# Cross-attention with residual, then a top-two mixture-of-experts layer

A Trainium2 kernel in raw Bass, and a series of changes to it. Each change is traced through the code, then its result is given.

The kernel walks over pairs of 128-row tiles in steps of eight slots, with the steps from -1 to 3 and the last five unrolled and a `Fori` loop between them. In a step the tensor engine does the attention of the current pair, prepares the next pair and runs routing, experts and combine for earlier pairs through three shared PSUM banks. Weights arrive by DMA in staging areas `raw[n]`, from which `act` writes a rounded high part and `dve` or `pool` the remainder, so that products keep more precision. The staging areas are views of `scratch`, `ebias` and `later`, which serve afterwards as work buffers such as `x1`, `xb` and `outb`. Every engine has its own queue, and counted semaphores such as `w_in[n]`, `w_hi`, `w_lo_dve` and `w_lo_pool` order the queues against each other.

## The inputs

The reference program's inputs, by name, type and shape:

~~~text
x: float32 [64, 128, 256]
ctx_768: float32 [64, 128, 192]
L0_xattn_Wq: float32 [256, 1024]
L0_xattn_Wkv: float32 [192, 2048]
L0_xattn_Wproj: float32 [1024, 256]
L0_xattn_bproj: float32 [256]
L0_ffn_gate_w: float32 [8, 256]
L0_ffn_expert_w: float32 [8, 256, 256]
L0_ffn_expert_b: float32 [8, 256]
L0_ffn_combine_w: float32 [256, 256]
~~~

## The kernel

This version passes the check below. Parts that the changes do not touch are left out, as marked.

~~~python
from contextlib import ExitStack
import concourse.bass as bass
from concourse import mybir
P = 128
F32 = mybir.dt.float32
F32R = mybir.dt.float32r
U32 = mybir.dt.uint32
ALU = mybir.AluOpType
ACT = mybir.ActivationFunctionType
AX_X = mybir.AxisListType.X
HALF = 64
HEAD_PAIRS = 8
SLOTS = HEAD_PAIRS
EPS = 1e-5
JOBS = [
    (0, "mid", "combine", 0, -3),
    (0, "late", "expert", 3, -2),
    (1, "mid", "value", 2, 0),
    (1, "late", "expert", 4, -2),
    (2, "mid", "value", 3, 0),
    (2, "late", "expert", 5, -2),
    (3, "mid", "turn_x1", 0, -1),
# ... lines 23 to 34 left out
BANKS = 3
PER_PAIR = {"expert": 8, "value": 4, "turn_x": 1, "turn_x1": 1, "gate": 1, "turn_gate": 1,
            "turn_mixed": 1, "combine": 1}
def plus(j, n):
    return j + n if n else j
def nth(j, per, k):
    return plus(j * per if per != 1 else j, k + 1)
def exists(j, pairs):
    return not isinstance(j, int) or 0 <= j < pairs
def wait(eng, sem, count):
    if not isinstance(count, int) or count > 0:
        eng.wait_ge(sem, count)
def steps(eng, pairs, step):
    for i in (-1, 0, 1, 2, 3):
        step(i, i % 2)
    with eng.Fori(4, pairs - 3, 2) as i:
        step(i, 0)
        step(i + 1, 1)
    for i in (pairs - 2, pairs - 1, pairs, pairs + 1, pairs + 2):
        step(i, i % 2)
def xattn_moe_kernel(nc, x, ctxT, wq, wkv, wkv_rest, wproj, bproj, gateT, expertT, expert_b, combineT, out):
    pairs = x.shape[0] // (2 * P)
    C = x.shape[1]
    D = wq.shape[1]
    E = gateT.shape[1]
# ... lines 60 to 62 left out
    with ExitStack() as stack:
        def sb(name, shape, dt=F32):
            return stack.enter_context(nc.sbuf_tensor(name, shape, dt))
        def sem(name):
            return stack.enter_context(nc.semaphore(name))
        def hilo(name, shape):
            return [sb(name + "_hi", shape, F32R), sb(name + "_lo", shape, F32R)]
        wq_s = hilo("wq_s", [P, 2, D])
        wkv0_s = hilo("wkv0_s", [P, 2 * D])
        wkvr_s = hilo("wkvr_s", [P, 2 * D])
# ... lines 73 to 79 left out
        ident = sb("ident", [P, P])
        minus_half = sb("minus_half", [P, 2])
        eps = sb("eps", [P, 2])
        expert_no = sb("expert_no", [P, E])
# ... lines 84 to 92 left out
        o_s = [hilo(f"o_s{b}", [P, 2, P]) for b in range(2)]
        later = sb("later", [P, 4, 2 * C])
        x1, xb, outb = (lambda y: (y[0:2], y[2], y[3]))([later[:, n, :].rearrange("p (t c) -> p t c", t=2)
                                                       for n in range(4)])
        x1T = [hilo(f"x1T{b}", [P, 2, N2]) for b in range(2)]
        mT_s = hilo("mT_s", [P, 2, N2])
        gate_s = sb("gate_s", [P, N2])
        scratch = sb("scratch", [P, 2, 2048])
        z = [scratch[:, 0, 0:512], scratch[:, 0, 512:1024]]
        th = [scratch[:, 0, 1024:1536], scratch[:, 0, 1536:2048]]
        acc = scratch[:, 1, 0:512]
        weighted = scratch[:, 1, 512:1024]
        mixed = scratch[:, 1, 1024:1536].rearrange("p (t c) -> p t c", t=2)
        xn2 = scratch[:, 1, 1536:2048].rearrange("p (t c) -> p t c", t=2)
        stats = [sb(f"stats{n}", [P, 2, 6]) for n in (1, 2)]
        mv = [sb(f"mv{n}", [P, 2, 2]) for n in (1, 2)]
# ... lines 109 to 116 left out
        top_atf = sb("top_atf", [P, 2, 2])
        neg_top = sb("neg_top", [P, 2])
        gate_exp = sb("gate_exp", [P, 2, 8])
        gate_sum = sb("gate_sum", [P, 2])
# ... lines 121 to 124 left out
        qk_ps = stack.enter_context(nc.psum_tensor("qk_ps", [P, 512], F32))
        s_ps = stack.enter_context(nc.psum_tensor("s_ps", [P, 512], F32))
        pT_ps = stack.enter_context(nc.psum_tensor("pT_ps", [P, 512], F32))
        o_ps = stack.enter_context(nc.psum_tensor("o_ps", [P, 512], F32))
        proj_ps = stack.enter_context(nc.psum_tensor("proj_ps", [P, 512], F32))
        gen_ps = [stack.enter_context(nc.psum_tensor(f"gen_ps{b}", [P, 512], F32)) for b in range(BANKS)]
        x_in, c_in, xres_in, gate_in, bias_in, out_stored = (
            sem(n) for n in ("x_in", "c_in", "xres_in", "gate_in", "bias_in", "out_stored"))
        w_in = [sem(f"w_in{n}") for n in range(7)]
        const_a, const_b, zeroed = sem("const_a"), sem("const_b"), sem("zeroed")
        w_hi, w_lo_dve, w_lo_pool, gate_w_ready = (
            sem(n) for n in ("w_hi", "w_lo_dve", "w_lo_pool", "gate_w_ready"))
        qk_made, s_made, pT_made, o_made, proj_made = (
            sem(n) for n in ("qk_made", "s_made", "pT_made", "o_made", "proj_made"))
        made = {k: sem("made_" + k) for k in PER_PAIR}
        qk_hi, exp_done, pT_hi, o_hi, ctx_hi, tanh_done, tanh_plus, gate_exp_done = (
            sem(n) for n in ("qk_hi", "exp_done", "pT_hi", "o_hi", "ctx_hi", "tanh_done", "tanh_plus", "gate_exp_done"))
        hi_of = {k: sem("hi_" + k) for k in ("value", "turn_x", "turn_x1", "turn_mixed")}
        qk_lo, max_done, inv_done, pT_lo, o_lo, x1_done, xn_done, xn2_done, silu_done = (
            sem(n) for n in ("qk_lo", "max_done", "inv_done", "pT_lo", "o_lo", "x1_done", "xn_done",
                             "xn2_done", "silu_done"))
        drained = {k: sem("drained_" + k) for k in PER_PAIR}
        bn_done = [sem(f"bn_done{n}") for n in (1, 2)]
        mv_done = [sem(f"mv_done{n}") for n in (1, 2)]
        top_done, route_step, route_done = sem("top_done"), sem("route_step"), sem("route_done")
        ctx_rest = sem("ctx_rest")
        ctx_lo, probs_done, xb_done, mix_step, mix_done, mixed_done = (
            sem(n) for n in ("ctx_lo", "probs_done", "xb_done", "mix_step", "mix_done", "mixed_done"))
        eps_done = [sem(f"eps_done{n}") for n in (1, 2)]
        rstd_done = [sem(f"rstd_done{n}") for n in (1, 2)]
        block = stack.enter_context(nc.Block())
        def jobs(u, position, i):
            for n, (slot, pos, kind, k, off) in enumerate(JOBS):
                if slot == u and pos == position and exists(plus(i, off), pairs):
                    yield kind, k, plus(i, off), off, n % BANKS
        def bank_free(pe, i, n):
            m = n
            while True:
                m -= BANKS
                step_back = -(m // len(JOBS))
                _, _, kind, k, off = JOBS[m % len(JOBS)]
                j = plus(i, off - step_back)
                if exists(j, pairs):
                    pe.wait_ge(drained[kind], nth(j, PER_PAIR[kind], k))
                    return
                if isinstance(i, int) and i - step_back < -1:
                    return
        raw = [scratch[:, 0, :], scratch[:, 1, :], ebias[:, :], later[:, :, :].rearrange("p n c -> p (n c)"),
               scratch[:, 0, :], scratch[:, 1, :], later[:, 3, :]]
        WEIGHTS = [
            (wq.rearrange("(a p) n -> p a n", p=P), raw[0].rearrange("p (a n) -> p a n", a=2)),
            (wkv[0:P, :], raw[1]),
            (wkv_rest, raw[2]),
            (wproj.rearrange("(g p) n -> p g n", p=P), raw[3].rearrange("p (g n) -> p g n", g=HEAD_PAIRS)),
            (expertT[0:P, :], raw[4]),
            (expertT[P:2 * P, :], raw[5]),
            (combineT.rearrange("(a p) n -> p a n", p=P), raw[6].rearrange("p (a n) -> p a n", a=2)),
        ]
        flat = lambda ap, s: ap.rearrange(s)
        whole = slice(0, 2 * D)
        SPLIT = [
            (0, whole, *[flat(w[:, :, :], "p a n -> p (a n)") for w in wq_s]),
            (1, whole, *[w[:, :] for w in wkv0_s]),
            (2, whole, *[w[:, :] for w in wkvr_s]),
            (3, whole, *[flat(w[:, :, :], "p g n -> p (g n)") for w in wproj_s]),
        ]
        for a in range(2):
            for q in range(4):
                cols = slice(q * 512, (q + 1) * 512)
                SPLIT.append((4 + a, cols, *[w[:, a, cols] for w in wexp_s]))
        SPLIT.append((6, slice(0, 2 * C), *[flat(w[:, :, :], "p a n -> p (a n)") for w in wcomb_s]))
        BY_VECTOR, EXPERTS_SPLIT = 3, len(SPLIT) - 1
        QSCALE = float(HALF) ** -0.5
        def weight_hi(act, n):
            which, cols, hi, _ = SPLIT[n]
            act.wait_ge(w_in[which], 16)
            act.activation(hi, raw[which][:, cols], ACT.Copy, scale=QSCALE if n == 0 else 1.0).then_inc(w_hi, 1)
        def weight_lo(eng, n, done):
            eng.wait_ge(w_hi, n + 1)
            which, cols, hi, lo = SPLIT[n]
            if n == 0:
                eng.scalar_tensor_tensor(out=lo, in0=raw[0], scalar=QSCALE, in1=hi.bitcast(F32),
                                         op0=ALU.mult, op1=ALU.subtract).then_inc(done, 1)
            else:
                rows = HALF if n == 2 else P
                eng.tensor_tensor(lo[0:rows, :], raw[which][0:rows, cols], hi[0:rows, :].bitcast(F32),
                                  ALU.subtract).then_inc(done, 1)
        @block.sync
        def _(sp):
            def load_x(j):
                wait(sp, made["turn_x"], j)
                sp.dma_start(x_raw[:, :, :], x_pairs[j]).then_inc(x_in, 16)
            def load_ctx(j):
                wait(sp, ctx_hi, j)
                wait(sp, ctx_lo, j)
                wait(sp, ctx_rest, j)
                sp.dma_start(c_raw[:, :, :], ctxT[j].rearrange("p (a n) -> p a n", a=2)).then_inc(c_in, 16)
            def load_weights(n):
                if n in (4, 5):
                    sp.wait_ge(w_lo_dve, n - 3)
                elif n == 6:
                    sp.wait_ge(w_lo_pool, 1)
                of, to = WEIGHTS[n]
                sp.dma_start(to, of).then_inc(w_in[n], 16)
            load_x(0)
            load_ctx(0)
            for n in range(4):
                load_weights(n)
            sp.dma_start(gate_raw[:, :, :], gateT.rearrange("(a p) e -> p a e", p=P)).then_inc(gate_in, 16)
            sp.dma_start(pbias[:, :], bproj.partition_broadcast(P)).then_inc(bias_in, 16)
            load_weights(4)
            load_weights(5)
            sp.wait_ge(w_lo_dve, BY_VECTOR)
            sp.dma_start(ebias[:, :], expert_b.partition_broadcast(P)).then_inc(bias_in, 16)
            load_weights(6)
            def step(i, par):
                if exists(plus(i, -3), pairs):
                    sp.wait_ge(drained["combine"], i - 2)
                    sp.dma_start(out_pairs[i - 3], outb[:, :, :]).then_inc(out_stored, 16)
                if exists(i, pairs):
                    wait(sp, x1_done, i)
                    sp.dma_start(xb[:, :, :], x_pairs[i]).then_inc(xres_in, 16)
                if exists(i + 2, pairs):
                    load_ctx(i + 2)
                    load_x(i + 2)
            steps(sp, pairs, step)
            sp.wait_ge(out_stored, 16 * pairs)
        @block.tensor
        def _(pe):
            def products(out_ap, terms, start=True, stop=True, skip=False):
                for n, (l, r) in enumerate(terms):
                    mm = pe.matmul(out_ap, l, r, start=start and n == 0, stop=stop and n == len(terms) - 1,
                                   skip_group_check=skip)
                return mm
            def three(lhs, rhs, pick_l, pick_r):
                return [(pick_l(lhs[a]), pick_r(rhs[b])) for a, b in ((0, 0), (0, 1), (1, 0))]
            def queries_keys(j, p, par):
                if p == 0:
                    pe.wait_ge(drained["turn_x"], nth(j, 1, 0))
                if isinstance(j, int) and j == 0 and p == 0:
                    pe.wait_ge(w_hi, BY_VECTOR)
                    pe.wait_ge(w_lo_dve, BY_VECTOR)
                wait(pe, qk_lo, nth(j, HEAD_PAIRS, p - 1))
                cols = slice(p * P, (p + 1) * P)
                bank = qk_ps
                terms = []
                for a in range(2):
                    terms += three(wq_s, xT[par], lambda w: w[:, a, cols], lambda y: y[:, a, :])
                products(bank[:, 0:N2], terms)
                hi, lo = cT[par]
# ... lines 275 to 300 left out
            def project(j, p):
                pe.wait_ge(o_lo, nth(j, HEAD_PAIRS, p))
                if p == 0:
                    wait(pe, x1_done, j)
                    if isinstance(j, int) and j == 0:
                        pe.wait_ge(w_lo_pool, 1)
                for t in range(2):
                    mm = products(proj_ps[:, t * C:(t + 1) * C], three(
# ... lines 309 to 311 left out
            def value(j, m, bank, par):
                c, t = m // 2, m % 2
                pe.wait_ge(ctx_lo, nth(j, 1, 0))
                pe.wait_ge(ctx_rest, nth(j, 1, 0))
                if isinstance(j, int) and j == 0 and m == 0:
                    pe.wait_ge(w_hi, BY_VECTOR)
                    pe.wait_ge(w_lo_dve, BY_VECTOR)
                hi, lo = cT[par]
                rows = slice(t * P, (t + 1) * P)
                cols = slice(D + c * 512, D + (c + 1) * 512)
                return products(bank[:, :], [
                    (hi[:, 0, rows], wkv0_s[0][:, cols]), (lo[:, rows], wkv0_s[0][:, cols]),
                    (hi[:, 0, rows], wkv0_s[1][:, cols]),
                    (hi[:, 1, rows], wkvr_s[0][:, cols]), (hi[:, 1, rows], wkvr_s[1][:, cols])])
            def turn(src, bank):
                for t in range(2):
                    for a in range(2):
                        mm = pe.transpose(bank[:, a * N2 + t * P:a * N2 + (t + 1) * P],
                                          src[:, t, a * P:(a + 1) * P], ident[:, :])
                return mm
            def gate(j, bank, par):
                pe.wait_ge(drained["turn_x1"], nth(j, 1, 0))
                if isinstance(j, int) and j == 0:
                    pe.wait_ge(gate_w_ready, 2)
                return products(bank[:, 0:N2], [(wgate[:, a, :], part[:, a, :]) for a in range(2) for part in x1T[par]])
            def turn_gate(j, bank):
                pe.wait_ge(drained["gate"], nth(j, 1, 0))
                for t in range(2):
                    mm = pe.transpose(bank[:, t * P:(t + 1) * P], gate_s[:, t * P:(t + 1) * P], ident[:, :])
                return mm
            def expert(j, k, bank, par):
                t, c = k // 4, k % 4
                if isinstance(j, int) and j == 0 and k == 0:
                    pe.wait_ge(w_lo_pool, EXPERTS_SPLIT - BY_VECTOR)
                terms = []
                for a in range(2):
                    terms += three(x1T[par], wexp_s, lambda y: y[:, a, t * P:(t + 1) * P],
                                   lambda w: w[:, a, c * 512:(c + 1) * 512])
                return products(bank[:, :], terms)
            def combine(j, bank):
                pe.wait_ge(drained["turn_mixed"], nth(j, 1, 0))
                if isinstance(j, int) and j == 0:
                    pe.wait_ge(w_lo_pool, len(SPLIT) - BY_VECTOR)
                for t in range(2):
                    terms = []
# ... lines 357 to 360 left out
            def general(i, u, position, par):
                for n, (slot, pos, kind, k, off) in enumerate(JOBS):
                    j = plus(i, off)
                    if slot != u or pos != position or not exists(j, pairs):
                        continue
                    bank_free(pe, i, n)
                    bank, jp = gen_ps[n % BANKS], (par + off) % 2
                    if kind == "expert":
                        mm = expert(j, k, bank, jp)
                    elif kind == "value":
                        mm = value(j, k, bank, jp)
                    elif kind == "turn_x":
                        pe.wait_ge(xn_done, nth(j, 1, 0))
                        mm = turn(x_raw, bank)
                    elif kind == "turn_x1":
                        pe.wait_ge(xn2_done, nth(j, 1, 0))
                        mm = turn(xn2, bank)
                    elif kind == "turn_mixed":
                        pe.wait_ge(mixed_done, nth(j, 2, 1))
                        mm = turn(mixed, bank)
                    elif kind == "gate":
                        mm = gate(j, bank, jp)
                    elif kind == "turn_gate":
                        mm = turn_gate(j, bank)
                    else:
                        mm = combine(j, bank)
                    mm.then_inc(made[kind], 1)
            pe.wait_ge(const_b, 1)
            def step(i, par):
                now, before, nxt = exists(i, pairs), exists(plus(i, -1), pairs), exists(i + 1, pairs)
                for u in range(SLOTS):
                    if now:
                        scores(i, u)
                    if u == 0 and before:
                        turn_probs(i - 1, 7)
                    if u > 0 and now:
                        turn_probs(i, u - 1)
                    if u < 6 and now:
                        queries_keys(i, u + 2, par)
                    if u >= 6 and nxt:
                        queries_keys(i + 1, u - 6, (par + 1) % 2)
                    general(i, u, "mid", par)
                    if u < 2 and before:
                        project(i - 1, 6 + u)
                    if u >= 2 and now:
                        project(i, u - 2)
                    if u == 0 and before:
                        attend(i - 1, 7)
                    if u > 0 and now:
                        attend(i, u - 1)
                    general(i, u, "late", par)
            steps(pe, pairs, step)
        def previous_expert(i, u):
            for slot, _, kind, k, off in JOBS:
                if kind == "expert" and slot == (u - 1) % SLOTS:
                    off -= u == 0
                    if exists(plus(i, off), pairs):
                        return k, plus(i, off), off
            return None
        @block.scalar
        def _(act):
            def split_hi(sem_in, count, pieces, done):
                act.wait_ge(sem_in, count)
                for to, of in pieces:
                    last = act.copy(to, of)
                last.then_inc(done, 1)
            def keys_values_ctx(j, par):
                act.wait_ge(c_in, (j + 1) * 16)
                wait(act, made["value"], nth(j, 4, 3 - 8))
                wait(act, qk_made, nth(j, HEAD_PAIRS, 7 - 16))
                act.copy(cT[par][0][:, :, :], c_raw[:, :, :]).then_inc(ctx_hi, 1)
            def exps(j, p):
# ... lines 433 to 435 left out
                for k in range(4):
                    last = act.activation(probs[p % 2][:, k, :], s_ps[:, k * P:(k + 1) * P], ACT.Exp,
                                          bias=neg_max[p % 2][:, k:k + 1], accum_out=sums[p % 2][:, k:k + 1])
                last.then_inc(exp_done, 1)
# ... lines 440 to 446 left out
            def pT(j, p):
                wait(act, o_made, nth(j, HEAD_PAIRS, p - 1))
                split_hi(pT_made, nth(j, HEAD_PAIRS, p), [(pT_s[0][:, :], pT_ps[:, :])], pT_hi)
            def attended(j, p):
                wait(act, proj_made, nth(j, HEAD_PAIRS, p - 2))
                bank, oh = o_ps[:, :].rearrange("p (t n) -> p t n", t=2), o_s[p % 2][0]
                split_hi(o_made, nth(j, HEAD_PAIRS, p), [
                    (oh[0:HALF, :, :], bank[0:HALF, :, 0:P]), (oh[HALF:P, :, :], bank[HALF:P, :, P:N2])], o_hi)
            def tanh(j, k):
                act.wait_ge(drained["expert"], nth(j, 8, k))
                wait(act, mix_done, nth(j, 8, k - 2))
                act.activation(th[k % 2], z[k % 2], ACT.Tanh, scale=0.5).then_inc(tanh_done, 1)
            def tanh_plus_one(j, k):
                act.wait_ge(tanh_done, nth(j, 8, k))
                act.activation(th[k % 2], th[k % 2], ACT.Copy, bias=1.0).then_inc(tanh_plus, 1)
            def general(i, u, par):
                for kind, k, j, off, b in jobs(u, "mid", i):
                    bank, jp = gen_ps[b], (par + off) % 2
                    if kind == "value":
                        c, t = k // 2, k % 2
                        wait(act, o_made, nth(j, HEAD_PAIRS, 3 + 4 * c - 8))
                        split_hi(made[kind], nth(j, 4, k), [(v_s[0][:, t, c * 512:(c + 1) * 512], bank[:, :])], hi_of[kind])
                    elif kind in ("turn_x", "turn_x1", "turn_mixed"):
                        if kind == "turn_x":
                            to = xT[jp][0]
                            wait(act, qk_made, nth(j, HEAD_PAIRS, 7 - 16))
                        elif kind == "turn_x1":
                            to = x1T[jp][0]
                            wait(act, made["expert"], nth(j, 8, 7 - 16))
                        else:
                            to = mT_s[0]
                            wait(act, made["combine"], plus(j, 0))
                        split_hi(made[kind], nth(j, 1, 0), [(to[:, :, :].rearrange("p a n -> p (a n)"), bank[:, :])],
                                 hi_of[kind])
            def gate_exps(j):
                act.wait_ge(top_done, nth(j, 1, 0))
                for t in range(2):
                    last = act.activation(gate_exp[:, t, :], top8[:, t, :], ACT.Exp,
                                          bias=neg_top[:, t:t + 1], accum_out=gate_sum[:, t:t + 1])
                last.then_inc(gate_exp_done, 1)
            def step(i, par):
                now, before, nxt = exists(i, pairs), exists(plus(i, -1), pairs), exists(i + 1, pairs)
                for u in range(SLOTS):
                    if u == 0 and before:
                        pT(i - 1, 7)
                    if u > 0 and now:
                        pT(i, u - 1)
                    if now:
                        exps(i, u)
                    if u == 6 and before:
                        gate_exps(i - 1)
                    e = previous_expert(i, u)
                    if u == 3 and nxt:
                        keys_values_ctx(i + 1, (par + 1) % 2)
                    if u < 6 and now:
                        qk(i, u + 2)
                    if u >= 6 and nxt:
                        qk(i + 1, u - 6)
                    if e is not None:
                        tanh(e[1], e[0])
                    general(i, u, par)
                    if e is not None:
                        tanh_plus_one(e[1], e[0])
                    if u == 0 and before:
                        attended(i - 1, 7)
                    if u > 0 and now:
                        attended(i, u - 1)
                    if isinstance(i, int) and i == -1 and u in (0, 3, 4):
                        weight_hi(act, (0, 3, 4).index(u))
                    if isinstance(i, int) and i == -1 and u == 7:
                        weight_hi(act, 3)
                        act.wait_ge(gate_in, 16)
                        act.copy(wgate[:, :, 0:E], gate_raw[:, :, :]).then_inc(gate_w_ready, 1)
                    if isinstance(i, int) and i == 0:
                        weight_hi(act, 4 + u)
                    if isinstance(i, int) and i == 1 and u == 0:
                        weight_hi(act, EXPERTS_SPLIT)
            act.wait_ge(zeroed, 2)
            steps(act, pairs, step)
        @block.vector
        def _(dve):
            def split_lo(hi_sem, count, pieces, done):
                dve.wait_ge(hi_sem, count)
                for lo, of, hi in pieces:
                    last = dve.tensor_tensor(lo, of, hi.bitcast(F32), ALU.subtract)
                last.then_inc(done, 1)
            def norm_stats(j, n, src):
                for t in range(2):
                    dve.bn_stats(stats[n][:, t, :], src[:, t, :]).then_inc(bn_done[n], 1)
            def stats_ready(j, n):
                dve.wait_ge(bn_done[n], nth(j, 2, 1))
                wait(dve, (xn_done, xn2_done)[n], plus(j, 0))
            def norm_merge(j, n):
                for t in range(2):
                    dve.bn_aggr(mv[n][:, t, :], stats[n][:, t, :]).then_inc(mv_done[n], 1)
            def normalise(j, n, src, to, done):
                dve.wait_ge(rstd_done[n], nth(j, 1, 0))
                for t in range(2):
                    last = dve.tensor_scalar(to[:, t, :], src[:, t, :], mv[n][:, t, 0:1], rstd[n][:, t:t + 1],
                                             ALU.subtract, ALU.mult)
                last.then_inc(done, 1)
            def rest_lo(j, par):
                dve.wait_ge(ctx_hi, nth(j, 1, 0))
                rest = cT[par][0][HALF:P, 1, :]
                dve.tensor_tensor(rest, c_raw[HALF:P, 1, :], rest.bitcast(F32), ALU.subtract).then_inc(ctx_rest, 1)
            def row_max(j, p):
                dve.wait_ge(s_made, nth(j, HEAD_PAIRS, p))
                wait(dve, exp_done, nth(j, HEAD_PAIRS, p - 2))
                dve.tensor_reduce(neg_max[p % 2][:, :], s_ps[:, :].rearrange("p (k n) -> p k n", k=4), AX_X,
                                  ALU.max, negate=True).then_inc(max_done, 1)
            def inverse(j, p):
                dve.wait_ge(exp_done, nth(j, HEAD_PAIRS, p))
                wait(dve, probs_done, nth(j, HEAD_PAIRS, p - 2))
                dve.reciprocal(inv_sums[p % 2][:, :], sums[p % 2][:, :]).then_inc(inv_done, 1)
# ... lines 561 to 567 left out
            def pT(j, p):
                split_lo(pT_hi, nth(j, HEAD_PAIRS, p), [(pT_s[1][:, :], pT_ps[:, :], pT_s[0][:, :])], pT_lo)
            def attended(j, p):
                bank, (oh, ol) = o_ps[:, :].rearrange("p (t n) -> p t n", t=2), o_s[p % 2]
                split_lo(o_hi, nth(j, HEAD_PAIRS, p), [
                    (ol[0:HALF, :, :], bank[0:HALF, :, 0:P], oh[0:HALF, :, :]),
                    (ol[HALF:P, :, :], bank[HALF:P, :, P:N2], oh[HALF:P, :, :])], o_lo)
            def expert_bias(j, k, par):
                c = k % 4
                dve.wait_ge(made["expert"], nth(j, 8, k))
                if isinstance(j, int) and j == 0 and k == 0:
                    dve.wait_ge(w_hi, EXPERTS_SPLIT)
                    dve.wait_ge(w_lo_pool, EXPERTS_SPLIT - BY_VECTOR)
                    dve.wait_ge(bias_in, 32)
                wait(dve, silu_done, nth(j, 8, k - 2))
# ... lines 583 to 586 left out
            def add_residual(j, par):
                dve.wait_ge(proj_made, nth(j, HEAD_PAIRS, 7))
                dve.wait_ge(xb_done, nth(j, 1, 0))
                flat_x1, flat_xb = (y[:, :, :].rearrange("p t c -> p (t c)") for y in (x1[par], xb))
                dve.tensor_tensor(flat_x1, proj_ps[:, :], flat_xb, ALU.add).then_inc(x1_done, 1)
# ... lines 592 to 598 left out
            def logits_ready(j):
                dve.wait_ge(drained["turn_gate"], nth(j, 1, 0))
                wait(dve, gate_exp_done, plus(j, 0))
            def link(ins, j, n):
                ins.then_inc(route_step, 1)
                dve.wait_ge(route_step, nth(j, 6, n))
            def route_top(j):
                for t in range(2):
                    last = dve.max(top8[:, t, :], logits[:, t, :])
                link(last, j, 0)
                dve.tensor_scalar(neg_top[:, :], top8[:, :, 0], -1.0, None, ALU.mult).then_inc(top_done, 1)
                for t in range(2):
                    last = dve.max_index(top_at[:, t, :], top8[:, t, :], logits[:, t, :])
# ... lines 612 to 616 left out
            def route_weights(j, par):
                dve.wait_ge(gate_exp_done, nth(j, 1, 0))
                link(dve.reciprocal(gate_inv[:, :], gate_sum[:, :]), j, 3)
                link(dve.scalar_tensor_tensor(out=top_w[:, :, :], in0=gate_exp[:, :, 0:2], scalar=0.5,
                                              in1=gate_inv[:, :].unsqueeze(2).broadcast_to([P, 2, 2]),
                                              op0=ALU.mult, op1=ALU.mult), j, 4)
                link(dve.tensor_tensor(chosen[:, :, :], chosen[:, :, :],
                                       top_w[:, :, :].rearrange("p t k -> p (t k)").unsqueeze(2).broadcast_to([P, 4, E]),
                                       ALU.mult), j, 5)
                wait(dve, mix_done, nth(j, 8, 7 - 16))
                both = chosen[:, :, :].rearrange("p (t k) e -> p t k e", k=2)
                dve.tensor_tensor(route_w[par][:, :, :], both[:, :, 0, :], both[:, :, 1, :],
                                  ALU.add).then_inc(route_done, 1)
            def general(i, u, par):
                for kind, k, j, off, b in jobs(u, "mid", i):
                    bank, jp = gen_ps[b], (par + off) % 2
                    if kind == "value":
                        c, t = k // 2, k % 2
                        cols = slice(c * 512, (c + 1) * 512)
                        split_lo(hi_of[kind], nth(j, 4, k), [(v_s[1][:, t, cols], bank[:, :], v_s[0][:, t, cols])],
                                 drained[kind])
                    elif kind in ("turn_x", "turn_x1", "turn_mixed"):
                        hi, lo = {"turn_x": xT[jp], "turn_x1": x1T[jp], "turn_mixed": mT_s}[kind]
                        flat2 = "p a n -> p (a n)"
                        split_lo(hi_of[kind], nth(j, 1, 0), [
                            (lo[:, :, :].rearrange(flat2), bank[:, :], hi[:, :, :].rearrange(flat2))], drained[kind])
                    elif kind == "gate":
                        dve.wait_ge(made[kind], nth(j, 1, 0))
                        wait(dve, made["turn_gate"], plus(j, 0))
                        dve.tensor_copy(gate_s[:, :], bank[:, 0:N2]).then_inc(drained[kind], 1)
                    elif kind == "turn_gate":
                        gate_logits(j, bank)
                    elif kind == "combine":
                        dve.wait_ge(made[kind], nth(j, 1, 0))
                        wait(dve, out_stored, j * 16)
                        dve.tensor_tensor(outb[:, :, :].rearrange("p t c -> p (t c)"), bank[:, :],
                                          x1[jp][:, :, :].rearrange("p t c -> p (t c)"),
                                          ALU.add).then_inc(drained[kind], 1)
            def step(i, par):
                now, before, nxt = exists(i, pairs), exists(plus(i, -1), pairs), exists(i + 1, pairs)
                nxtp = (par + 1) % 2
                for u in range(SLOTS):
                    e = previous_expert(i, u)
                    if now:
                        row_max(i, u)
                    if u == 6 and before:
                        logits_ready(i - 1)
                    if u == 3 and before:
                        wait(dve, made["turn_x1"], i - 1)
                        normalise(i - 1, 1, x1[nxtp], xn2, xn2_done)
                    if u < 2 and before:
                        attended(i - 1, 6 + u)
                    if u >= 2 and now:
                        attended(i, u - 2)
                    if u == 2 and before:
                        add_residual(i - 1, nxtp)
                    if u == 6 and before:
                        route_top(i - 1)
                    if u == 0 and before:
                        pT(i - 1, 7)
                    if u > 0 and now:
                        pT(i, u - 1)
                    if e is not None:
                        expert_bias(e[1], e[0], (par + e[2]) % 2)
                    if u == 0 and nxt:
                        dve.wait_ge(x_in, (i + 2) * 16)
                        norm_stats(i + 1, 0, x_raw)
                    if u == 2 and before:
                        dve.wait_ge(x1_done, nth(i - 1, 1, 0))
                        norm_stats(i - 1, 1, x1[nxtp])
                    if u == 0 and nxt:
                        stats_ready(i + 1, 0)
                    if u == 2 and before:
                        stats_ready(i - 1, 1)
                    if u == 4 and nxt:
                        rest_lo(i + 1, nxtp)
                    if now:
                        inverse(i, u)
                    if u == 3 and nxt:
                        normalise(i + 1, 0, x_raw, x_raw, xn_done)
                    if u == 0 and nxt:
                        norm_merge(i + 1, 0)
                    if u == 2 and before:
                        norm_merge(i - 1, 1)
                    if u < 6 and now:
                        qk(i, u + 2)
                    if u >= 6 and nxt:
                        qk(i + 1, u - 6)
                    if u == 6 and before:
                        route_weights(i - 1, nxtp)
                    general(i, u, par)
                    if isinstance(i, int) and i == -1 and u in (0, 3, 4):
                        weight_lo(dve, (0, 3, 4).index(u), w_lo_dve)
                    if isinstance(i, int) and i == 0 and u == 2:
                        dve.wait_ge(gate_w_ready, 1)
                        dve.tensor_tensor(wgate[:, :, E:2 * E], gate_raw[:, :, :], wgate[:, :, 0:E].bitcast(F32),
                                          ALU.subtract).then_inc(gate_w_ready, 1)
            for e in range(E):
                last = dve.memset(expert_no[:, e:e + 1], float(e))
            last.then_inc(const_a, 1)
            dve.memset(wkvr_s[1][HALF:P, :].bitcast(F32), 0.0)
            dve.wait_ge(const_a, 1)
            steps(dve, pairs, step)
        @block.gpsimd
        def _(pool):
            def split_ctx_lo(j, par):
                pool.wait_ge(ctx_hi, nth(j, 1, 0))
                hi, lo = cT[par]
                pool.tensor_tensor(lo[:, :], c_raw[:, 0, :], hi[:, 0, :].bitcast(F32),
                                   ALU.subtract).then_inc(ctx_lo, 1)
            def rsqrt(j, n):
                pool.wait_ge(mv_done[n], nth(j, 2, 1))
                wait(pool, rstd_done[n], plus(j, 0))
                pool.tensor_tensor(var_eps[n][:, :], mv[n][:, :, 1], eps[:, :], ALU.add).then_inc(eps_done[n], 1)
                pool.wait_ge(eps_done[n], nth(j, 1, 0))
                pool.tensor_tensor(rstd[n][:, :], var_eps[n][:, :], minus_half[:, :], ALU.pow).then_inc(rstd_done[n], 1)
            def normalise_probs(j, p):
                pool.wait_ge(inv_done, nth(j, HEAD_PAIRS, p))
# ... lines 735 to 738 left out
            def silu(j, k):
                pool.wait_ge(tanh_plus, nth(j, 8, k))
                pool.tensor_tensor(th[k % 2], th[k % 2], z[k % 2], ALU.mult).then_inc(silu_done, 1)
            def mix(j, k, par):
# ... lines 743 to 747 left out
                if c == 0:
                    wait(pool, mixed_done, nth(j, 2, t - 1))
                    pool.tensor_tensor(acc.rearrange("p (e c) -> p e c", e=2), src, w, ALU.mult).then_inc(mix_done, 1)
                    return
                adds = 6 * 1
                wait(pool, mix_step, nth(j, adds, 3 * t + c - 2))
# ... lines 754 to 756 left out
                if c == 3:
                    pool.wait_ge(mix_step, nth(j, adds, 3 * t + 2))
                    wait(pool, made["turn_mixed"], plus(j, 0))
                    pool.tensor_tensor(mixed[:, t, :], acc[:, 0:C], acc[:, C:2 * C], ALU.add).then_inc(mixed_done, 1)
            def add_proj_bias(j):
                if isinstance(j, int) and j == 0:
                    pool.wait_ge(bias_in, 32)
                pool.wait_ge(xres_in, (j + 1) * 16)
                for t in range(2):
                    last = pool.tensor_tensor(xb[:, t, :], xb[:, t, :], pbias[:, :], ALU.add)
                last.then_inc(xb_done, 1)
            def step(i, par):
                now, before, nxt = exists(i, pairs), exists(plus(i, -1), pairs), exists(i + 1, pairs)
                nxtp = (par + 1) % 2
                for u in range(SLOTS):
                    if u == 1 and nxt:
                        rsqrt(i + 1, 0)
                    if now:
                        normalise_probs(i, u)
                    if u == 2 and before:
                        rsqrt(i - 1, 1)
                    if (e := previous_expert(i, u)) is not None:
                        silu(e[1], e[0])
                        mix(e[1], e[0], (par + e[2]) % 2)
                    if u == 3 and nxt:
                        split_ctx_lo(i + 1, nxtp)
                    if u == 5 and now:
                        add_proj_bias(i)
                    if isinstance(i, int) and i == -1 and u == 7:
                        weight_lo(pool, 3, w_lo_pool)
                    if isinstance(i, int) and i == 0:
                        weight_lo(pool, 4 + u, w_lo_pool)
                    if isinstance(i, int) and i == 1 and u == 0:
                        weight_lo(pool, EXPERTS_SPLIT, w_lo_pool)
            for b in range(2):
                for part in k_s[b]:
                    pool.memset(part[:, :, :].bitcast(F32), 0.0)
            pool.memset(wgate[:, :, :].bitcast(F32), 0.0)
            pool.memset(eps[:, :], EPS)
            pool.memset(minus_half[:, :], -0.5).then_inc(zeroed, 2)
            pool.memset(ident[:, :], 0.0).then_inc(const_b, 1)
            pool.wait_ge(const_b, 1)
            pool.affine_select(out=ident[:, :], in_=ident[:, :], compare_op=ALU.not_equal, fill=1.0, base=0,
                               pattern=[[-1, P]], channel_multiplier=1).then_inc(const_b, 1)
            steps(pool, pairs, step)
def kernel(x, ctx_768, L0_xattn_Wq, L0_xattn_Wkv, L0_xattn_Wproj, L0_xattn_bproj, L0_ffn_gate_w,
           L0_ffn_expert_w, L0_ffn_expert_b, L0_ffn_combine_w):
# ... lines 804 to 807 left out
    B, S, C = x.shape
    K = ctx.shape[2]
# ... lines 810 to 827 left out
    args = [nc.dram_tensor(k, v.shape, mybir.dt.from_np(v.dtype), kind="ExternalInput").ap() for k, v in arrays.items()]
    args.append(nc.dram_tensor("out_dram", (B * S, C), F32, kind="ExternalOutput").ap())
    xattn_moe_kernel(nc, *args)
    got = run_bass_kernel_spmd(nc, [arrays], core_ids=[0]).results[0]["out_dram"]
    return got.reshape(B, S, C)
~~~

## The check

Each version is built for the chip and then run in the instruction-level simulator with its race detector on. The run must end, and the outputs must be finite and agree with the reference within bounds. A version can fail by a data race (a PSUM bank conflict among them), a semaphore race, a deadlock, NaN or inf, wrong values, a read of memory that it has not written, or a refusal by the build. The simulator fills memory that was never written with NaN and refuses most reads of bytes that still belong to an earlier tile.

## Change 1, to the kernel above

~~~diff
--- before.py
+++ after.py
@@ -236,17 +236,20 @@
             load_weights(5)
             sp.wait_ge(w_lo_dve, BY_VECTOR)
             sp.dma_start(ebias[:, :], expert_b.partition_broadcast(P)).then_inc(bias_in, 16)
-            load_weights(6)
             def step(i, par):
                 if exists(plus(i, -3), pairs):
                     sp.wait_ge(drained["combine"], i - 2)
                     sp.dma_start(out_pairs[i - 3], outb[:, :, :]).then_inc(out_stored, 16)
                 if exists(i, pairs):
+                    if isinstance(i, int) and i == 0:
+                        sp.wait_ge(w_lo_pool, 1)
                     wait(sp, x1_done, i)
                     sp.dma_start(xb[:, :, :], x_pairs[i]).then_inc(xres_in, 16)
                 if exists(i + 2, pairs):
                     load_ctx(i + 2)
                     load_x(i + 2)
+                if isinstance(i, int) and i == 0:
+                    load_weights(6)
             steps(sp, pairs, step)
             sp.wait_ge(out_stored, 16 * pairs)
         @block.tensor
~~~

The load of the combine weights, `load_weights(6)`, moves on the `sp` queue from before the steps to the end of step 0, and a wait on `w_lo_pool` now precedes that step's load of `xb`. Two things are to be checked: whether `xb` is loaded only after the last read of `raw[3]`, and whether `load_weights(6)` can be reached without `sp` waiting on work that itself needs `w_in[6]`.

`raw[3]` is all four quarters of `later`, and `xb` is the third of them. Two instructions read `raw[3]`: `weight_hi(act, 3)`, which raises `w_hi` to 4, and `weight_lo(pool, 3, w_lo_pool)`, which waits for `w_hi` at `n + 1` = 4 and raises `w_lo_pool` to 1. In step 0 `wait(sp, x1_done, i)` has count 0 and emits nothing, so `sp.wait_ge(w_lo_pool, 1)` guards the DMA. When it passes, both reads are over.

`load_weights(6)` now follows `load_ctx(2)` and `load_x(2)`, which wait for `ctx_hi`, `ctx_lo`, `ctx_rest` and `made["turn_x"]` at 2. `act`, `pool` and `dve` raise the first three in slots 3 and 4 of step 0. The turn of pair 1 precedes `queries_keys(1, 0)` at slot 6, which waits for its `drained["turn_x"]`.

`w_in[6]` is awaited only by `weight_hi(act, EXPERTS_SPLIT)`, at the end of slot 0 of step 1. Its results are wanted by `combine` in step 3, through `w_lo_pool` at 10. Nothing in step 0 needs the load, so `sp` reaches it.

Verdict: it passes the check.

Result: the version passed the check.

## Change 2, on top of change 1

~~~diff
--- before.py
+++ after.py
@@ -236,6 +236,7 @@
             load_weights(5)
             sp.wait_ge(w_lo_dve, BY_VECTOR)
             sp.dma_start(ebias[:, :], expert_b.partition_broadcast(P)).then_inc(bias_in, 16)
+            load_weights(6)
             def step(i, par):
                 if exists(plus(i, -3), pairs):
                     sp.wait_ge(drained["combine"], i - 2)
@@ -514,10 +515,9 @@
                         attended(i - 1, 7)
                     if u > 0 and now:
                         attended(i, u - 1)
-                    if isinstance(i, int) and i == -1 and u in (0, 3, 4):
-                        weight_hi(act, (0, 3, 4).index(u))
-                    if isinstance(i, int) and i == -1 and u == 7:
-                        weight_hi(act, 3)
+                    if isinstance(i, int) and i == -1 and u == 4:
+                        for n in range(BY_VECTOR + 1):
+                            weight_hi(act, n)
                         act.wait_ge(gate_in, 16)
                         act.copy(wgate[:, :, 0:E], gate_raw[:, :, :]).then_inc(gate_w_ready, 1)
                     if isinstance(i, int) and i == 0:
@@ -525,6 +525,7 @@
                     if isinstance(i, int) and i == 1 and u == 0:
                         weight_hi(act, EXPERTS_SPLIT)
             act.wait_ge(zeroed, 2)
+            act.activation(neg_top[:, :], minus_half[:, :], ACT.Exp)
             steps(act, pairs, step)
         @block.vector
         def _(dve):
@@ -708,8 +709,9 @@
                     if u == 6 and before:
                         route_weights(i - 1, nxtp)
                     general(i, u, par)
-                    if isinstance(i, int) and i == -1 and u in (0, 3, 4):
-                        weight_lo(dve, (0, 3, 4).index(u), w_lo_dve)
+                    if isinstance(i, int) and i == -1 and u == 4:
+                        for n in range(BY_VECTOR):
+                            weight_lo(dve, n, w_lo_dve)
                     if isinstance(i, int) and i == 0 and u == 2:
                         dve.wait_ge(gate_w_ready, 1)
                         dve.tensor_tensor(wgate[:, :, E:2 * E], gate_raw[:, :, :], wgate[:, :, 0:E].bitcast(F32),
@@ -785,7 +787,7 @@
                         split_ctx_lo(i + 1, nxtp)
                     if u == 5 and now:
                         add_proj_bias(i)
-                    if isinstance(i, int) and i == -1 and u == 7:
+                    if isinstance(i, int) and i == -1 and u == 4:
                         weight_lo(pool, 3, w_lo_pool)
                     if isinstance(i, int) and i == 0:
                         weight_lo(pool, 4 + u, w_lo_pool)
~~~

The first four weight splits are gathered into slot 4 of step -1, an early Exp writes `neg_top`, and a `load_weights(6)` call is added before the steps. Two things are to be checked: whether every write of `raw[6]` has landed before `weight_hi` and `weight_lo` read it under `w_in[6]`, and whether the early write of `neg_top` is ordered before the one in `route_top`.

The diff adds a `load_weights(6)` before `def step`, and the call under `i == 0` at the end of `step` stays. Each copies `combineT` into `raw[6]`, which is `later[:, 3, :]`, and adds 16 to `w_in[6]`: the count goes to 16 and then to 32. In slot 0 of step 1 `weight_hi(act, EXPERTS_SPLIT)` waits for 16 only, and `weight_lo` on `pool` waits only for the `w_hi` that follows.

The first copy satisfies that 16. The second is issued after `load_x(2)`, and the next DMA behind it, `xb` for pair 1, waits for `x1_done` at 1, which `dve` raises from slot 2 of step 1. So no later completion vouches for it either, and `act` can read `raw[6]` while the second copy writes it. The bytes are the same, so a chip would read the same values here, but the read is unordered.

The early Exp precedes `weight_hi(act, 0)` on the in-order `act` queue. `dve` waits for `w_hi` in step -1, before `route_top` in step 1, so `neg_top` is ordered. The race on `later` remains.

Verdict: it fails with a data race.

Result: the version failed with a data race.

~~~text
RaceCondition: Single-core race (core 0)
READ(later) without proper synchronization with prior op WRITE(later) that updates w_in6 to 32, but this READ only waited on w_in6 >= 16. The prior op is SDMA packets on HWDGE queue of SP (qSPDynamicHW) engines 0,1,2,3,4,5,6,7,8,9,10,11,12,13,14,15 (#17 on engine 0).
Prior Instruction I-83 :  SP DMACopy wait:S[w_lo_pool]>=1 out=[dt.float32@later_set+1536:[[2048, 128], [256, 2], [1, 256]]] in=[dt.float32@in_combineT_set:[[256, 128], [32768, 2], [1, 256]]] queue=qSPDynamicHW mode=Copy oob_is_err=True cce_op=AluOpType.bypass single_packet=False ant_dge_precooked=True  update:S[w_in6]+=16
[cut]
~~~

## Change 3, on top of change 1

~~~diff
--- before.py
+++ after.py
@@ -241,8 +241,6 @@
                     sp.wait_ge(drained["combine"], i - 2)
                     sp.dma_start(out_pairs[i - 3], outb[:, :, :]).then_inc(out_stored, 16)
                 if exists(i, pairs):
-                    if isinstance(i, int) and i == 0:
-                        sp.wait_ge(w_lo_pool, 1)
                     wait(sp, x1_done, i)
                     sp.dma_start(xb[:, :, :], x_pairs[i]).then_inc(xres_in, 16)
                 if exists(i + 2, pairs):
@@ -514,10 +512,9 @@
                         attended(i - 1, 7)
                     if u > 0 and now:
                         attended(i, u - 1)
-                    if isinstance(i, int) and i == -1 and u in (0, 3, 4):
-                        weight_hi(act, (0, 3, 4).index(u))
-                    if isinstance(i, int) and i == -1 and u == 7:
-                        weight_hi(act, 3)
+                    if isinstance(i, int) and i == -1 and u == 4:
+                        for n in range(BY_VECTOR + 1):
+                            weight_hi(act, n)
                         act.wait_ge(gate_in, 16)
                         act.copy(wgate[:, :, 0:E], gate_raw[:, :, :]).then_inc(gate_w_ready, 1)
                     if isinstance(i, int) and i == 0:
@@ -525,6 +522,7 @@
                     if isinstance(i, int) and i == 1 and u == 0:
                         weight_hi(act, EXPERTS_SPLIT)
             act.wait_ge(zeroed, 2)
+            act.activation(neg_top[:, :], minus_half[:, :], ACT.Exp)
             steps(act, pairs, step)
         @block.vector
         def _(dve):
@@ -708,8 +706,9 @@
                     if u == 6 and before:
                         route_weights(i - 1, nxtp)
                     general(i, u, par)
-                    if isinstance(i, int) and i == -1 and u in (0, 3, 4):
-                        weight_lo(dve, (0, 3, 4).index(u), w_lo_dve)
+                    if isinstance(i, int) and i == -1 and u == 4:
+                        for n in range(BY_VECTOR):
+                            weight_lo(dve, n, w_lo_dve)
                     if isinstance(i, int) and i == 0 and u == 2:
                         dve.wait_ge(gate_w_ready, 1)
                         dve.tensor_tensor(wgate[:, :, E:2 * E], gate_raw[:, :, :], wgate[:, :, 0:E].bitcast(F32),
@@ -785,7 +784,7 @@
                         split_ctx_lo(i + 1, nxtp)
                     if u == 5 and now:
                         add_proj_bias(i)
-                    if isinstance(i, int) and i == -1 and u == 7:
+                    if isinstance(i, int) and i == -1 and u == 4:
                         weight_lo(pool, 3, w_lo_pool)
                     if isinstance(i, int) and i == 0:
                         weight_lo(pool, 4 + u, w_lo_pool)
~~~

The first four weight splits are gathered into slot 4 of step -1, an early Exp writes `neg_top`, and the `w_lo_pool` wait before step 0's load of `xb` is removed. Two things are to be checked: whether the gathered splits wait on nothing that is queued behind them, and whether the remaining waits on `sp` order the load of `xb` after every read of `raw[3]`.

At slot 4 of step -1 `act` now waits for `w_in[0]` to `w_in[3]` and `gate_in`. `sp` issues those five loads before its first wait on a split, `w_lo_dve` at 1 in `load_weights(4)`. `dve` waits for `w_hi` at 1, 2 and 3 and `pool` for 4, which the four calls on `act` supply. `tensor` waits for all three of the `dve` splits, and the third already stood at slot 4, so nothing waits on work behind it.

`raw[3]` is the whole of `later`, 2048 columns, and `xb` is columns 1024 to 1535. `weight_lo(pool, 3, w_lo_pool)` reads all of them, right after `split_ctx_lo(i + 1, nxtp)` of slot 3. Before the load of `xb`, `sp` waits for `w_lo_dve` at 3, `ctx_hi`, `ctx_lo` and `ctx_rest` at 1, and `made["turn_x"]` at 1; `wait(sp, x1_done, 0)` emits nothing. On `pool` these reach `ctx_lo`, one instruction short of the subtraction. The turn of pair 0 does not depend on it: `tensor` first waits for `w_lo_pool` in `project` of step 0.

So `pool` can still be reading when the DMA puts rows of `x` in place of `wproj`.

Verdict: it fails with a data race.

Result: the version failed with a data race.

~~~text
RaceCondition: Single-core race (core 0)
WRITE(later) without proper synchronization with prior op READ(later) which is Pool instruction #18, but this WRITE is only synchronized with Pool instructions through #17. The current op is SDMA packets on HWDGE queue of SP (qSPDynamicHW) engines 0,1,2,3,4,5,6,7,8,9,10,11,12,13,14,15 (#13 on engine 0).
Prior Instruction I-7843 :  PL TensorTensor wait:S[w_hi]>=4 out=[dt.float32r@wproj_s_lo_set:[[2048, 128], [1, 2048]]] in=[dt.float32@later_set:[[2048, 128], [1, 2048]], dt.float32@wproj_s_hi_set:[[2048, 128], [1, 2048]]] op=AluOpType.subtract  update:S[w_lo_pool]++1
[cut]
~~~

## Change 4, on top of change 1

~~~diff
--- before.py
+++ after.py
@@ -241,8 +241,6 @@
                     sp.wait_ge(drained["combine"], i - 2)
                     sp.dma_start(out_pairs[i - 3], outb[:, :, :]).then_inc(out_stored, 16)
                 if exists(i, pairs):
-                    if isinstance(i, int) and i == 0:
-                        sp.wait_ge(w_lo_pool, 1)
                     wait(sp, x1_done, i)
                     sp.dma_start(xb[:, :, :], x_pairs[i]).then_inc(xres_in, 16)
                 if exists(i + 2, pairs):
@@ -525,6 +523,7 @@
                     if isinstance(i, int) and i == 1 and u == 0:
                         weight_hi(act, EXPERTS_SPLIT)
             act.wait_ge(zeroed, 2)
+            act.activation(neg_top[:, :], minus_half[:, :], ACT.Exp)
             steps(act, pairs, step)
         @block.vector
         def _(dve):
@@ -785,7 +784,7 @@
                         split_ctx_lo(i + 1, nxtp)
                     if u == 5 and now:
                         add_proj_bias(i)
-                    if isinstance(i, int) and i == -1 and u == 7:
+                    if isinstance(i, int) and i == -1 and u == 4:
                         weight_lo(pool, 3, w_lo_pool)
                     if isinstance(i, int) and i == 0:
                         weight_lo(pool, 4 + u, w_lo_pool)
~~~

The `w_lo_pool` wait before step 0's load of `xb` is removed, the pool's `weight_lo` of entry 3 moves from slot 7 to slot 4 of step -1, and an early Exp writes `neg_top`. Two things are to be checked: whether the load of `xb` still follows every read of `raw[3]`, and whether the pool's earlier wait on `w_hi` holds up nothing that `weight_hi(act, 3)` depends on.

`load_weights(3)` writes `wproj` over all 2048 columns of `later`, and `xb` is columns 1024 to 1535. Only `weight_hi(act, 3)` waits for `w_in[3]`, still at slot 7 of step -1. Before the load of `xb`, `sp` waits for `w_lo_dve` at 3, which rests on entries 0 to 2, for `ctx_hi`, `ctx_lo` and `ctx_rest` at 1, and for `made["turn_x"]` at 1. That turn precedes `queries_keys(0, 0)` at slot 6, which waits for its drain.

None of these implies `w_in[3]` at 16, and no DMA issued behind `wproj` is awaited either. The Trainium skill, "DMA: Bandwidth & Descriptors", states that one queue does not order two DMAs' writes. The two writes of `later` are therefore unordered. The reads by `act` and `pool` are unguarded too, but the first of them stands at the end of slot 7, so the writes clash first. A chip could split rows of `x` as `wproj`.

`pool` waiting at slot 4 for `w_hi` at 4 holds up nothing: its `rsqrt` and `split_ctx_lo` stand at slots 1 and 3, and slots 5 to 7 of step -1 are empty. The race on `later` stands.

Verdict: it fails with a data race.

Result: the version failed with a data race.

~~~text
RaceCondition: Single-core race (core 0)
WRITE(later) without proper synchronization with prior op WRITE(later) that updates w_in3 to 16, but this WRITE only waited on w_in3 >= 0. Both are SDMA packets (numbered per (queue, engine) ring, over the whole run, in the order their producers registered them): prior is packets on HWDGE queue of SP (qSPDynamicHW) engines 0,1,2,3,4,5,6,7,8,9,10,11,12,13,14,15 (#5 on engine 0); current is packets on HWDGE queue of SP (qSPDynamicHW) engines 0,1,2,3,4,5,6,7,8,9,10,11,12,13,14,15 (#13 on engine 0): same ring (engine 0), but no packet from #5 up to (not including) #13 carries DMB or WB, and a bit  [cut]
[cut]
~~~
